# A change to a kernel

A Trainium2 kernel in raw Bass. Each change is traced through the code before it is run; then its result is given, and at the end why.

## The inputs

From the reference program:

~~~python
kernel_name = 'mk_conv_seq_d4_conv_nchw1024_f5b9f1'
~~~

The reference program's inputs, by name, type and shape:

~~~text
x: float32 [2, 1024, 64, 64]
L0_conv_w1: float32 [256, 1024, 1, 1]
L0_conv_g1: float32 [256]
L0_conv_b1: float32 [256]
L0_conv_m1: float32 [256]
L0_conv_v1: float32 [256]
L0_conv_w_off: float32 [18, 256, 3, 3]
L0_conv_b_off: float32 [18]
L0_conv_w2: float32 [256, 256, 3, 3]
L0_conv_g2: float32 [256]
L0_conv_b2: float32 [256]
L0_conv_m2: float32 [256]
L0_conv_v2: float32 [256]
L0_conv_w3: float32 [1024, 256, 1, 1]
L0_conv_g3: float32 [1024]
L0_conv_b3: float32 [1024]
L0_conv_m3: float32 [1024]
L0_conv_v3: float32 [1024]
L1_conv_w1: float32 [256, 1024, 1, 1]
L1_conv_w2: float32 [256, 256, 3, 3]
L1_conv_w3: float32 [1024, 256, 1, 1]
L1_conv_scale1: float32 [256]
L1_conv_bias1: float32 [256]
L1_conv_scale2: float32 [256]
L1_conv_bias2: float32 [256]
L1_conv_scale3: float32 [1024]
L1_conv_bias3: float32 [1024]
L2_conv_w1: float32 [256, 1024, 1, 1]
L2_conv_gn1_scale: float32 [256]
L2_conv_gn1_bias: float32 [256]
L2_conv_w_off: float32 [27, 256, 3, 3]
L2_conv_b_off: float32 [27]
L2_conv_w2: float32 [256, 256, 3, 3]
L2_conv_gn2_scale: float32 [256]
L2_conv_gn2_bias: float32 [256]
L2_conv_w3: float32 [1024, 256, 1, 1]
L2_conv_gn3_scale: float32 [1024]
L2_conv_gn3_bias: float32 [1024]
L3_conv_w_conv1: float32 [256, 1024]
L3_conv_bn1_s: float32 [256]
L3_conv_bn1_b: float32 [256]
L3_conv_wq: float32 [256, 256]
L3_conv_bnq_s: float32 [256]
L3_conv_bnq_b: float32 [256]
L3_conv_wk: float32 [256, 256]
L3_conv_bnk_s: float32 [256]
L3_conv_bnk_b: float32 [256]
L3_conv_wv: float32 [256, 256]
L3_conv_bnv_s: float32 [256]
L3_conv_bnv_b: float32 [256]
L3_conv_pos_h: float32 [256, 3, 1]
L3_conv_pos_w: float32 [256, 1, 3]
L3_conv_bnatt_s: float32 [256]
L3_conv_bnatt_b: float32 [256]
L3_conv_w_conv3: float32 [1024, 256]
L3_conv_bn3_s: float32 [1024]
L3_conv_bn3_b: float32 [1024]
~~~

## The kernel

This version passes the check below. Parts that the changes do not touch are left out, as marked.

~~~python
from contextlib import ExitStack, contextmanager
import numpy as np
import concourse.bass as bass
from concourse import mybir
ALU = mybir.AluOpType
ACT = mybir.ActivationFunctionType
AX = mybir.AxisListType
F32 = mybir.dt.float32
U32 = mybir.dt.uint32
ds = bass.ds
P = 128
NB = 2
CIN, CB = 1024, 256
KI, KB = CIN // P, CB // P
H = W = 64
FR = H + 2
PIX = H * W
TP = 512
RT = TP // W
NT = PIX // TP
SUB = TP // P
NSUB = NT * SUB
TAPS = 9
# ... lines 24 to 28 left out
UNITS = TAPS * SUB
RING = 6
# ... lines 31 to 43 left out
COLUMN, NPAR = {}, 0
# ... lines 45 to 47 left out
PRIMED = {
    "tensor": {"A_mm": 4, "B0_tr": 2, "B2_tr": 2, "C0_tr": 2, "C0_mm": 2, "C2_tr": 2, "C2_mm": 2,
               "D_c3": 8, "H_lg": 4, "H_br": 4},
    "scalar": {"A_ev": 4, "B0_tev": 2, "B2_tev": 2, "C0_ev": 2, "C2_ev": 2, "C0_h": 2, "C2_d": 2,
               "D_mid": 2, "D_ev": 2, "F_ev": 8, "G_mid": 2, "G_qev": 4, "H_mid": 2},
    "vector": {"B0_of": 2, "B2_of": 2, "C0_cmb": 40, "C2_cmb": 40, "C0_rs": 8, "C2_bs": 2,
               "D_rs": 8, "D_bs": 2, "F_bs": 8, "G_rs": 8, "G_vev": 2, "H_rs": 8, "H_pv": 4, "H_sub": 4},
# ... lines 55 to 60 stand in the diff
            return ctx.enter_context(nc.sbuf_tensor(name, shape, dt))
        sems = {}
        def sem(name):
            if name not in sems:
                sems[name] = ctx.enter_context(nc.semaphore(name))
            return sems[name]
        def settle(e):
            e.sem_inc(sem(f"settled_{e.engine.name}"), 1)
        @contextmanager
        def pairs(e, n=NT):
# ... lines 71 to 76 stand in the diff
        x1 = nc.dram_tensor("x1", (NB, CIN, PIX), F32, kind="Internal").ap()
        x2 = nc.dram_tensor("x2", (NB, CIN, PIX), F32, kind="Internal").ap()
        x3 = nc.dram_tensor("x3", (NB, CIN, PIX), F32, kind="Internal").ap()
# ... lines 80 to 83 left out
        def tile_of(a, b, t):
            return a[b].rearrange("(k p) n -> p k n", p=P)[:, :, ds(t * TP, TP)]
        hp = sb("hp", [P, KB, FR, FR])
        hq = sb("hq", [P, KB, FR, FR])
        w1s = sb("w1s", [P, KI, CB])
        w2s = sb("w2s", [P, TAPS, KB, CB])
# ... lines 90 to 92 left out
        X = [sb("X0", [P, KI, TP]), sb("X1", [P, KI, TP])]
        mid = sb("mid", [P, KB, TP])
# ... lines 95 to 132 left out
        samp = view(arena, RING * 1024, 2, SUB, CB)
        sampT = view(arena, RING * 1024 + 2048, 2, KB, TP)
# ... lines 135 to 143 left out
        ps = ctx.enter_context(nc.psum_tensor("ps", [P, 8, TP], F32))
        acc_ps = ps[:, 6:8, :].rearrange("p a (s c) -> p (a s) c", c=CB)
# ... lines 146 to 148 left out
        DER = {1: (0, KB), 2: (4, KB), 3: (8, KI)}
        def bn0(i, m):
            at, n = DER[i]
            return der[:, at + m:at + m + 1], der[:, at + n + m:at + n + m + 1]
        def inner(frame, c, t):
            return frame[:, c, ds(t * RT + 1, RT), 1:W + 1]
        def shifted(frame, c, t, tap):
            return frame[:, c, ds(t * RT + tap // 3, RT), tap % 3:tap % 3 + W]
        def rows(ap):
            return ap.rearrange("p (r w) -> p r w", w=W)
# ... lines 159 to 163 left out
        def sbias(key, m):
            s, b = SCALE_BIAS[key]
            return col(s, m), col(b, m)
        TAIL3 = {"C0": lambda m: bn0(3, m), "D": lambda m: sbias("L1_3", m),
# ... lines 168 to 170 left out
        COEF_STEPS = {"B0": 17, "B2": 20}
        def taps(ap):
            return ap.rearrange("p (k h) -> p k h", k=TAPS)
        def taps_last(ap):
            return ap.rearrange("p (k h) -> p h k", k=TAPS)
# ... lines 176 to 187 stand in the diff
            prime(sp, "sync")
            for dst, src in ((par[:, :], params), (ident[:, :], ident_d), (headstrip[:, :], headstrip_d),
# ... lines 190 to 192 left out
                sp.dma_start(dst, src).then_inc(sem("s_const"), 16)
# ... lines 194 to 198 left out
            def load_tiles(src, b, ld, freed):
                for u in range(2):
                    sp.dma_start(X[u][:, :, :], tile_of(src, b, u)).then_inc(sem(ld + str(u)), 16)
# ... lines 202 to 243 left out
                sp.wait_ge(sem("C0_c1"), b * (2 * NT) + 2 * NT)
# ... lines 245 to 280 left out
        def _(pool):
# ... lines 282 to 294 left out
                        pool.wait_ge(sem(name + "_tr"), b * NT + t0 + u + 1)
# ... lines 296 to 298 left out
            def gathers(name, bname, b):
# ... lines 300 to 302 left out
                with pairs(pool) as t0:
                    g0 = b * NT + t0
                    for u in range(2):
                        pool.wait_ge(sem(name + "_cmb"), g0 * UNITS + u * UNITS + 4)
# ... lines 307 to 309 left out
                        for n in range(UNITS):
                            k, s = divmod(n, SUB)
                            pool.wait_ge(sem(name + "_cmb"), g0 * UNITS + u * UNITS + n + 41 - RING)
                            settle(pool)
                            nc.gpsimd.indirect_dma_start(
                                out=ring[:, n % RING, :, :].rearrange("p a b -> p (a b)"), out_offset=None,
                                in_=tab_rows,
                                in_offset=bass.IndirectOffsetOnAxis(
                                    ap=idxw[:, u, s * TAPS + k:s * TAPS + k + 1], axis=1))\
# ... lines 319 to 337 stand in the diff
                gathers("C0", "B0", b)
                for i in (1, 2, 3):
                    if i == 2:
                        windows("B2", hq, b)
                        gathers("C2", "B2", b)
# ... lines 343 to 353 left out
        def _(pe):
# ... lines 355 to 364 left out
            def conv3(m, bank, src):
                for c in range(KB):
                    mm = pe.matmul(ps[:, bank, :], w3s[:, c, m * P:(m + 1) * P], src(c),
                                   start=(c == 0), stop=(c == KB - 1))
                return mm
            def phase_b(name, frame, n, b):
                def turn_offsets(g0, u):
# ... lines 372 to 374 left out
                    for s in range(SUB):
                        tr = pe.transpose(ps[:, 6 + u, s * 32:s * 32 + n],
                                          spare[0:n, u, s * P:(s + 1) * P], ident[0:n, 0:n])
                    tr.then_inc(sem(name + "_pe"), 1)
                with pairs(pe) as t0:
                    g0 = b * NT + t0
                    for u in range(2):
                        pe.wait_ge(sem(name + "_win"), g0 + u + 1)
                        pe.wait_ge(sem(name + "_tev"), g0 + u + 1)
                        for s in range(SUB):
                            for c in range(KB):
                                tr = pe.transpose(
                                    ps[:, 2 * u + s // 2, (s % 2) * CB + c * P:(s % 2) * CB + (c + 1) * P],
                                    win[:, u, c, s * P:(s + 1) * P], ident[:, :])
                        tr.then_inc(sem(name + "_tr"), 1)
                        if u == 1:
                            turn_offsets(g0, 0)
                        for k in range(TAPS):
                            for c in range(KB):
                                mm = pe.matmul(ps[0:n, 4 + u, :], woffs[:, k, c, 0:n],
                                               shifted(frame, c, t0 + u, k), start=(k == 0 and c == 0),
# ... lines 396 to 423 stand in the diff
                    if m >= 4 or banks_busy:
                        pe.wait_ge(sem(name + "_rs"), g0 * KI + u * KI + m + 5)
                    conv3(m, banks[m % 4], lambda c: mid[:, c, :]).then_inc(sem(name + "_c3"), 1)
            def next_conv1(name, g0, u, bank):
                conv1(X[u], bank, lambda k: pe.wait_ge(sem(name + "_xo"), g0 * KI + u * KI + k + 1))\
                    .then_inc(sem(name + "_c1"), 2)
# ... lines 430 to 437 left out
            def logits(g, u, j):
                k, c = divmod(j, KB)
                m = 2 * HG if k == TAPS - 1 else P
# ... lines 441 to 447 stand in the diff
            def turn_logits(g):
                pe.wait_ge(sem("H_lt"), g * 3 + 3)
                for s in range(SUB):
                    for i in range(3):
                        m = P if i < 2 else 2 * HG
                        tr = pe.transpose(ps[:, s, i * P:i * P + m], logit[i][0:m, s * P:(s + 1) * P],
                                          ident[0:m, 0:m])
                    tr.then_inc(sem("H_px"), 1)
            def first(g, t, u):
                for j in range(KB * TAPS):
                    logits(g, u, j)
                turn_logits(g)
            def step(g, t, u, more):
# ... lines 461 to 476 stand in the diff
                pe.wait_ge(sem("H_rs"), b * (NT * KI) + 8)
                with pairs(pe) as t0:
                    g0 = b * NT + t0
                    for u in range(2):
                        pe.wait_ge(sem(f"A_ld{u}"), g0 * 8 + 16)
                        pe.wait_ge(sem("A_ev"), g0 * 2 + 2 * u + 2)
                        conv1(X[u], 2 * u).then_inc(sem("A_mm"), 2)
                pe.wait_ge(sem("w_B0"), b * 16 + 16)
                pe.wait_ge(sem("A_ev"), b * (2 * NT) + 2 * NT + 4)
                phase_b("B0", hp, NOFF[0], b)
# ... lines 487 to 500 stand in the diff
                with pairs(pe) as t0:
                    g0 = b * NT + t0
                    for u in range(2):
                        pe.wait_ge(sem("D_mid"), g0 * 2 + u * 2 + 2)
                        for k in range(TAPS):
                            for c in range(KB):
                                for m in range(KB):
                                    mm = pe.matmul(ps[:, 4 + m, :], w2s[:, k, c, m * P:(m + 1) * P],
                                                   shifted(hp, c, t0 + u, k), start=(k == 0 and c == 0),
                                                   stop=(k == TAPS - 1 and c == KB - 1))
                        mm.then_inc(sem("D_mm"), 2)
                        tail("D", g0, u, g0 * 2 + u * 2 + 4, True)
                        pe.wait_ge(sem("D_ev"), g0 * 2 + u * 2 + 2)
                        pe.wait_ge(sem("D_bs"), g0 * 2 + u * 2 + 2)
                        next_conv1("D", g0, u, 6)
                norm(1, b)
                pe.wait_ge(sem("w_B2"), b * 16 + 16)
                phase_b("B2", hq, NOFF[2], b)
# ... lines 519 to 530 stand in the diff
                with pairs(pe) as t0:
                    g0 = b * NT + t0
                    for u in range(2):
                        for m in range(KI):
                            pe.wait_ge(sem("F_ev"), g0 * KI + u * KI + m + 1)
                            pe.wait_ge(sem("F_bs"), g0 * KI + u * KI + m + 1)
                            conv3(m, m, lambda c: inner(hp, c, t0 + u)).then_inc(sem("F_mm"), 1)
                pe.wait_ge(sem("F_ev"), b * (NT * KI) + NT * KI + 8)
# ... lines 539 to 562 left out
        def _(act):
# ... lines 564 to 566 left out
            def turn_b(name, b):
                with pairs(act) as t0:
                    g0 = b * NT + t0
                    for u in range(2):
                        act.wait_ge(sem(name + "_tr"), g0 + u + 3)
                        act.wait_ge(sem(name + "_ttf"), g0 + u + 1)
                        for i in range(2):
                            last = nc.scalar.activation(
# ... lines 575 to 613 stand in the diff
                    last = nc.scalar.activation(frame[:, c, 1:H + 1, 1:W + 1], frame[:, c, 1:H + 1, 1:W + 1],
# ... lines 615 to 626 stand in the diff
                    keep_logits(g, i)
                exps(g)
# ... lines 629 to 651 stand in the diff
                    for u in range(2):
                        act.wait_ge(sem("A_mm"), g0 * 2 + 2 * u + 6)
                        for m in range(KB):
                            s, t = bn0(1, m)
# ... lines 656 to 676 stand in the diff
                        act.wait_ge(sem("D_mm"), g0 * 2 + u * 2 + 2)
                        act.wait_ge(sem("D_c3"), g0 * KI + u * KI + 8)
                        for m in range(KB):
# ... lines 680 to 686 stand in the diff
                                .then_inc(sem("D_ev"), 1)
                act.wait_ge(sem("D_ev"), b * (2 * NT) + 2 * NT + 2)
                normalise(1, hq, b)
                turn_b("B2", b)
# ... lines 691 to 704 stand in the diff
                with pairs(act) as t0:
                    g0 = b * NT + t0
                    for u in range(2):
                        act.wait_ge(sem("F_xf"), g0 + u + 1)
                        for m in range(KI):
                            act.wait_ge(sem("F_mm"), g0 * KI + u * KI + m + 1)
                            nc.scalar.activation(X[u][:, m, :], ps[:, m, :], ACT.Copy)\
                                .then_inc(sem("F_ev"), 1)
                        act.wait_ge(sem("F_ev"), g0 * KI + u * KI + KI + 8)
                        act.dma_start(tile_of(yb, b, t0 + u), X[u][:, :, :]).then_inc(sem(f"F_st{u}"), 16)
                act.wait_ge(sem("N_st"), b * 3 + 3)
# ... lines 716 to 722 stand in the diff
                            nc.scalar.activation(mid[:, m, :], ps[:, m, :], ACT.Relu, bias=t, scale=s)\
                                .then_inc(sem("G_mid"), 1)
                        for j in range(2):
                            for m in range(KB):
                                act.wait_ge(sem("G_qk"), g0 * 6 + u * 6 + 2 * j + m + 1)
                                s, t = sbias(("bnq", "bnk")[j], m)
                                dst = inner(hp, m, t0 + u) if j else rows(qb[:, m, ds((t0 + u) * TP, TP)])
                                nc.scalar.activation(dst, rows(ps[:, 2 + 2 * j + m, :]), ACT.Relu,
                                                     bias=t, scale=s).then_inc(sem("G_qev"), 1)
# ... lines 732 to 734 left out
        def _(dve):
            prime(dve, "vector")
            nc.vector.memset(arena[:, 0:TABLE // (P * 17)], 0.0).then_inc(sem("s_zero"), 1)
            nc.vector.memset(hp[:, :, :, :], 0.0).then_inc(sem("s_pads"), 1)
# ... lines 739 to 797 left out
            def offsets(name, li, n, b):
                with pairs(dve) as t0:
                    g0 = b * NT + t0
                    for u in range(2):
                        dve.wait_ge(sem(name + "_cm"), g0 + u + 1)
                        nc.vector.tensor_scalar(spare[0:n, u, :], ps[0:n, 4 + u, :], boffs[0:n, li:li + 1],
                                                None, ALU.add).then_inc(sem(name + "_ot"), 1)
                        dve.wait_ge(sem(name + "_pe"), g0 + u + 1)
                        nc.vector.tensor_copy(
# ... lines 807 to 849 stand in the diff
                def link(ins):
# ... lines 851 to 854 left out
                for c in range(n):
                    last = nc.vector.bn_aggr(mv[:, c, :], stats[:, c, :, :].rearrange("p t s -> p (t s)"))
                last.then_inc(sem("N_mv"), 1)
# ... lines 858 to 868 left out
                link(nc.vector.tensor_tensor(gns[:, 0, 0:n], gnt[:, 2, 0:n], par[:, sc:sc + n], ALU.mult))
                link(nc.vector.tensor_tensor(gnt[:, 3, 0:n], ps[:, 0, 0:n], gns[:, 0, 0:n], ALU.mult))
# ... lines 871 to 915 stand in the diff
                    product(g, t, u, j)
                less_max(g)
                sums(g)
# ... lines 919 to 964 stand in the diff
                with pairs(dve) as t0:
                    g0 = b * NT + t0
                    for u in range(2):
# ... lines 968 to 973 left out
                        for m in range(KB):
                            dve.wait_ge(sem("G_qk"), g0 * 6 + u * 6 + 4 + m + 1)
                            s, t = sbias("bnv", m)
                            nc.vector.tensor_scalar(inner(hq, m, t0 + u), rows(ps[:, 6 + m, :]), s, t,
                                                    ALU.mult, ALU.add).then_inc(sem("G_vev"), 1)
# ... lines 979 to 1038 left out
~~~

## The check

Each version is built for the chip and then run in the instruction-level simulator with its race detector on. The run must end, and the outputs must be finite and agree with the reference within bounds. A version can fail by a data race, a semaphore race, a deadlock, NaN or inf, wrong values, a read of memory that it has not written, or a refusal by the build. The simulator fills memory that was never written with NaN and refuses most reads of bytes that still belong to an earlier tile. The race detector takes semaphore waits and drains, with what follows from them, as order. Queue order serves between TensorE's matmuls and transposes, except in the row-tile case below; on another engine it does not order a compute instruction's write after an earlier compute instruction's read, whatever the distance. It also counts as data races, when nothing orders them, two engines on one PSUM bank and 32-partition quadrant, reads included; two matmuls from different row tiles of one tiling mode into one bank and quadrant; and two Pool instructions in which different Q7 cores both read or both write the same 16 partitions, the cores being counted from each operand's start partition. A wait on an engine's compute instruction covers its earlier compute instructions. Most reads of SBUF or PSUM bytes last written under another tensor's name are refused, padding included.

## Change 1, to the kernel above

~~~diff
--- before.py
+++ after.py
@@ -55,6 +55,18 @@
     "gpsimd": {"H_ac": 2},
     "sync": {"B0_ttf": 2, "B2_ttf": 2, "F_xf": 2},
 }
+class Tile:
+    def __init__(self, base, off=0, per=1):
+        self.base, self.off, self.per = base, off, per
+    def __sub__(self, n):
+        return Tile(self.base, self.off - n)
+    def next(self):
+        return Tile(self.base, self.off + 1)
+    def __mul__(self, per):
+        return Tile(self.base, self.off, per)
+    def __add__(self, n):
+        at = self.base * self.per if self.per > 1 else self.base
+        return at + (self.off * self.per + n)
 def build(nc, x, w1, w2, w3, woff, boff, wqkv, params, pos, ident_d, headstrip_d, gmat_d, grid_d, out):
     with ExitStack() as ctx:
         def sb(name, shape, dt=F32):
@@ -71,6 +83,11 @@
             settle(e)
             with e.Fori(0, n // 2) as i:
                 yield i * 2
+        @contextmanager
+        def once(e, b):
+            settle(e)
+            with e.Fori(0, 1) as i:
+                yield b * NT + i
         def prime(e, engine):
             for name, n in PRIMED[engine].items():
                 e.sem_inc(sem(name), n)
@@ -176,12 +193,23 @@
         def heads(ap, s):
             return ap[:, s, :].rearrange("p (a h) -> p a h", a=1).broadcast_to([P, TAPS, HEADS])
         def attention(e, b, first, step):
-            first(b * NT, 0, 0)
+            with once(e, b) as g0:
+                first(Tile(g0), 0, 0)
             with pairs(e, NT - 2) as t0:
                 for u in range(2):
-                    step(b * NT + t0 + u, t0 + u, u, True)
-            step(b * NT + (NT - 2), NT - 2, 0, True)
-            step(b * NT + (NT - 1), NT - 1, 1, False)
+                    step(Tile(b * NT + t0 + u), t0 + u, u, True)
+            for u in range(2):
+                with once(e, b) as g0:
+                    step(Tile(g0, NT - 2 + u), NT - 2 + u, u, u == 0)
+        def deformable(e, b, step, drain):
+            for t in range(2):
+                with once(e, b) as g0:
+                    step(Tile(g0, t), t, t, t)
+            with pairs(e, NT - 2) as t0:
+                for u in range(2):
+                    step(Tile(b * NT + t0 + (2 + u)), t0 + (2 + u), u, 2)
+            with once(e, b) as g0:
+                drain(Tile(g0, NT), NT, 0)
         block = ctx.enter_context(nc.Block())
         @block.sync
         def _(sp):
@@ -319,19 +347,19 @@
                                 .then_inc(sem(name + f"_g{n % RING}"), 16)
             def first(g, t, u):
                 for s in range(SUB):
-                    pool.wait_ge(sem("H_rc"), g * 4 + s + 1)
+                    pool.wait_ge(sem("H_rc"), g * 4 + (s + 1))
                     nc.gpsimd.tensor_tensor(taps(lg[:, s, :]), taps(lg[:, s, :]), heads(rmx, s), ALU.mult)\
                         .then_inc(sem("H_at"), 1)
             def step(g, t, u, more):
                 for k in range(1, TAPS):
                     for c in range(KB):
                         i = (k - 1) * KB + c
-                        pool.wait_ge(sem("H_pv"), g * 18 + k * KB + c + 1 + 4)
-                        pool.wait_ge(sem("H_ac"), g * 16 + i + 1)
+                        pool.wait_ge(sem("H_pv"), g * 18 + (k * KB + c + 1 + 4))
+                        pool.wait_ge(sem("H_ac"), g * 16 + (i + 1))
                         nc.gpsimd.tensor_tensor(acc_v[:, c, :], acc_v[:, c, :],
                                                 vprod[:, i % 4, :], ALU.add).then_inc(sem("H_ac"), 1)
                 if more:
-                    first(g + 1, t + 1, 1 - u)
+                    first(g.next(), t + 1, 1 - u)
             with pool.Fori(0, NB) as b:
                 pool.wait_ge(sem("A_ev"), b * (2 * NT) + 2 * NT + 4)
                 windows("B0", hp, b)
@@ -396,28 +424,66 @@
                                                stop=(k == TAPS - 1 and c == KB - 1))
                         mm.then_inc(sem(name + "_cm"), 1)
                     turn_offsets(g0, 1)
-            def deform(name, g0, u):
+            def deform(name, g, u, single, prev, before0, after):
                 def turn(k):
                     K = u * TAPS + k
-                    pe.wait_ge(sem(name + "_cmb"), g0 * UNITS + u * UNITS + 4 * k + 4 + 40)
-                    pe.wait_ge(sem(name + "_ev"), g0 * TAPS + K + 1)
+                    pe.wait_ge(sem(name + "_cmb"), g * UNITS + (4 * k + 4 + 40))
+                    pe.wait_ge(sem(name + "_ev"), g * TAPS + (k + (2 if single else 1)))
                     for c in range(KB):
                         for s in range(SUB):
-                            tr = pe.transpose(ps[:, 2 * (K % 2) + c, s * P:(s + 1) * P],
+                            tr = pe.transpose(ps[:, (0 if single else 2 * (K % 2)) + c, s * P:(s + 1) * P],
                                               samp[:, K % 2, s, c * P:(c + 1) * P], ident[:, :])
                     tr.then_inc(sem(name + "_tr"), 1)
-                turn(0)
                 for k in range(TAPS):
-                    if k + 1 < TAPS:
-                        turn(k + 1)
-                    K = u * TAPS + k
-                    pe.wait_ge(sem(name + "_ev"), g0 * TAPS + K + 3)
-                    for c in range(KB):
-                        for m in range(KB):
-                            mm = pe.matmul(ps[:, 4 + m, :], w2s[:, k, c, m * P:(m + 1) * P],
-                                           sampT[:, K % 2, c, :], start=(k == 0 and c == 0),
-                                           stop=(k == TAPS - 1 and c == KB - 1))
-                    mm.then_inc(sem(name + "_mm"), 1)
+                    turn(k)
+                    if k == 0:
+                        if prev:
+                            conv2(name, g - 1, 1 - u, TAPS - 1)
+                        continue
+                    if k == 1:
+                        before0()
+                    conv2(name, g, u, k - 1)
+                    after(k - 1)
+            def conv2(name, g, u, k):
+                pe.wait_ge(sem(name + "_ev"), g * TAPS + (k + 3))
+                for c in range(KB):
+                    for m in range(KB):
+                        mm = pe.matmul(ps[:, 4 + m, :], w2s[:, k, c, m * P:(m + 1) * P],
+                                       sampT[:, (u * TAPS + k) % 2, c, :], start=(k == 0 and c == 0),
+                                       stop=(k == TAPS - 1 and c == KB - 1))
+                mm.then_inc(sem(name + "_mm"), 1)
+            def tail0(g, u, k):
+                if k == 0:
+                    pe.wait_ge(sem("C0_mid"), g * 2 + 2)
+                    pe.wait_ge(sem("C0_h"), g * 2 + 2)
+                for m in (2 * k, 2 * k + 1):
+                    if m < KI:
+                        if m >= 2:
+                            pe.wait_ge(sem("C0_rs"), g * KI + (m - 1 + 8))
+                        conv3(m, 2 + m % 2, lambda c: mid[:, c, :]).then_inc(sem("C0_c3"), 1)
+                    elif m < 2 * KI:
+                        j = m - KI
+                        pe.wait_ge(sem("C0_xo"), g * KI + (j + 1))
+                        for i in range(KB):
+                            mm = pe.matmul(ps[:, 2 + i, :], w1s[:, j, i * P:(i + 1) * P], X[u][:, j, :],
+                                           start=(j == 0), stop=(j == KI - 1))
+                        if j == KI - 1:
+                            mm.then_inc(sem("C0_c1"), 2)
+            def step0(g, t, u, prev):
+                deform("C0", g, u, True, prev,
+                       lambda: pe.wait_ge(sem("C0_mid"), g * 2 + 0) if prev else None,
+                       lambda k: tail0(g - 1, 1 - u, k) if prev else None)
+            def drain0(g, t, u):
+                conv2("C0", g - 1, 1, TAPS - 1)
+                for k in range(KI):
+                    tail0(g - 1, 1, k)
+            def step2(g, t, u, prev):
+                def before0():
+                    pe.wait_ge(sem("C2_d"), g * 2 + 2)
+                    pe.wait_ge(sem("C2_bs"), g * 2 + 2)
+                deform("C2", g, u, False, prev, before0, lambda k: None)
+            def drain2(g, t, u):
+                conv2("C2", g - 1, 1, TAPS - 1)
             def tail(name, g0, u, mid_count, banks_busy, banks=(0, 1, 2, 3)):
                 pe.wait_ge(sem(name + "_mid"), mid_count)
                 for m in range(KI):
@@ -441,7 +507,7 @@
                 at = P - HG - (k % 4) * 2 * HG - c * HG
                 if j == 0:
                     pe.wait_ge(sem("H_sub"), g * 4 + 4)
-                pe.wait_ge(sem("H_pd"), g * 18 + j + 1)
+                pe.wait_ge(sem("H_pd"), g * 18 + (j + 1))
                 pe.matmul(ps[0:m, k // 4, :], headstrip[:, at:at + m], kprod[:, (u * 18 + j) % 4, :],
                           start=(k % 4 == 0 and c == 0), stop=(c == KB - 1 and (k % 4 == 3 or k == TAPS - 1)))\
                     .then_inc(sem("H_lg"), 1)
@@ -461,16 +527,16 @@
                 pe.wait_ge(sem("H_rs"), g * KI + 8)
                 for j in range(KB * TAPS):
                     if more:
-                        logits(g + 1, 1 - u, j)
+                        logits(g.next(), 1 - u, j)
                     J = u * 18 + j
-                    pe.wait_ge(sem("H_wd"), g * 18 + j + 1)
-                    pe.wait_ge(sem("H_pv"), g * 18 + j + 1)
+                    pe.wait_ge(sem("H_wd"), g * 18 + (j + 1))
+                    pe.wait_ge(sem("H_pv"), g * 18 + (j + 1))
                     for s in range(SUB):
                         tr = pe.transpose(ps[:, 4 + J % 4, s * P:(s + 1) * P],
                                           wide[:, J % 4, s, :], ident[:, :])
                     tr.then_inc(sem("H_br"), 1)
                 if more:
-                    turn_logits(g + 1)
+                    turn_logits(g.next())
                 tail("H", g, 0, g * 2 + 4, False, (4, 5, 6, 7))
             with pe.Fori(0, NB) as b:
                 pe.wait_ge(sem("w_A"), b * 16 + 16)
@@ -487,14 +553,7 @@
                 pe.wait_ge(sem("w_C0"), b * 48 + 48)
                 pe.wait_ge(sem("B0_tev"), b * NT + NT + 2)
                 pe.wait_ge(sem("B0_of"), b * NT + NT + 2)
-                with pairs(pe) as t0:
-                    g0 = b * NT + t0
-                    for u in range(2):
-                        pe.wait_ge(sem("C0_rs"), g0 * KI + u * KI + 8)
-                        pe.wait_ge(sem("C0_h"), g0 * 2 + u * 2 + 2)
-                        deform("C0", g0, u)
-                        tail("C0", g0, u, g0 * 2 + u * 2 + 2, False)
-                        next_conv1("C0", g0, u, 4)
+                deformable(pe, b, step0, drain0)
                 pe.wait_ge(sem("w_D"), b * 48 + 48)
                 pe.wait_ge(sem("C0_h"), b * (2 * NT) + 2 * NT + 2)
                 pe.wait_ge(sem("C0_rs"), b * (NT * KI) + NT * KI + 8)
@@ -519,12 +578,7 @@
                 pe.wait_ge(sem("w_C2"), b * 16 + 16)
                 pe.wait_ge(sem("B2_tev"), b * NT + NT + 2)
                 pe.wait_ge(sem("B2_of"), b * NT + NT + 2)
-                with pairs(pe) as t0:
-                    g0 = b * NT + t0
-                    for u in range(2):
-                        pe.wait_ge(sem("C2_d"), g0 * 2 + u * 2 + 2)
-                        pe.wait_ge(sem("C2_bs"), g0 * 2 + u * 2 + 2)
-                        deform("C2", g0, u)
+                deformable(pe, b, step2, drain2)
                 norm(2, b)
                 pe.wait_ge(sem("w_F"), b * 16 + 16)
                 pe.wait_ge(sem("N2_ok"), b + 1)
@@ -575,39 +629,76 @@
                                 tt[:, u, 2 * i:2 * i + 2, :].rearrange("p s c -> p (s c)"),
                                 ps[:, 2 * u + i, :], ACT.Copy)
                         last.then_inc(sem(name + "_tev"), 1)
-            def deform(name, g0, u):
-                def turned(k):
-                    K = u * TAPS + k
-                    act.wait_ge(sem(name + "_tr"), g0 * TAPS + K + 3)
-                    act.wait_ge(sem(name + "_mm"), g0 * TAPS + K + 1)
-                    for c in range(KB):
-                        last = nc.scalar.activation(sampT[:, K % 2, c, :], ps[:, 2 * (K % 2) + c, :], ACT.Copy)
-                    last.then_inc(sem(name + "_ev"), 1)
-                act.wait_ge(sem(name + "_cst"), g0 + u + 1)
+            def turned(name, g, u, k):
+                K = u * TAPS + k
+                act.wait_ge(sem(name + "_tr"), g * TAPS + (k + 3))
+                act.wait_ge(sem(name + "_mm"), g * TAPS + (k + 1))
+                for c in range(KB):
+                    bank = c + (0 if name == "C0" else 2 * (K % 2))
+                    last = nc.scalar.activation(sampT[:, K % 2, c, :], ps[:, bank, :], ACT.Copy)
+                last.then_inc(sem(name + "_ev"), 1)
+            def deform(name, g, u, prev, after):
+                act.wait_ge(sem(name + "_cst"), g * 1 + 1)
                 for k in range(TAPS):
                     for s in range(SUB):
                         n = k * SUB + s
-                        N = u * UNITS + n
-                        act.wait_ge(sem(name + f"_g{n % RING}"),
-                                    g0 * (UNITS // RING * 16) + (N // RING) * 16 + 16)
+                        act.wait_ge(sem(name + f"_g{n % RING}"), g * (UNITS // RING * 16) + ((n // RING) * 16 + 16))
                         if n % 2 == 0:
-                            act.wait_ge(sem(name + "_cmb"), g0 * UNITS + N + 38)
+                            act.wait_ge(sem(name + "_cmb"), g * UNITS + (n + 38))
                         nc.scalar.activation(acc_ps[:, n % 4, :], ring[:, n % RING, 0, :], ACT.Copy,
                                              scale=coefw[:, u, 0, s * TAPS + k:s * TAPS + k + 1])\
                             .then_inc(sem(name + "_mul"), 1)
                     if k:
-                        turned(k - 1)
-                turned(TAPS - 1)
-            def finish(name, g0, u, dst, b, t, buf=None):
-                X_ = X[u if buf is None else buf]
-                for m in range(KI):
-                    act.wait_ge(sem(name + "_rs"), g0 * KI + u * KI + m + 9)
+                        turned(name, g, u, k - 1)
+                    elif prev:
+                        turned(name, g - 1, 1 - u, TAPS - 1)
+                    after(k)
+            def finish(name, g, u, dst, b, t, ms=range(KI)):
+                for m in ms:
+                    act.wait_ge(sem(name + "_rs"), g * KI + (m + 9))
                     bias = TAIL3[name](m)[1] if name != "G" else gns[:, 1, m:m + 1]
-                    nc.scalar.activation(X_[:, m, :], X_[:, m, :], ACT.Relu, bias=bias)\
+                    nc.scalar.activation(X[u][:, m, :], X[u][:, m, :], ACT.Relu, bias=bias)\
                         .then_inc(sem(name + "_xo"), 1)
-                act.wait_ge(sem(name + "_xo"), g0 * KI + u * KI + KI)
-                act.dma_start(tile_of(dst, b, t), X_[:, :, :])\
-                    .then_inc(sem(name + f"_xst{u if buf is None else buf}"), 16)
+                if ms[-1] == KI - 1:
+                    act.wait_ge(sem(name + "_xo"), g * KI + KI)
+                    act.dma_start(tile_of(dst, b, t), X[u][:, :, :]).then_inc(sem(name + f"_xst{u}"), 16)
+            def mid0(g):
+                act.wait_ge(sem("C0_mm"), g * TAPS + (TAPS + 2))
+                for m in range(KB):
+                    s, t = bn0(2, m)
+                    nc.scalar.activation(mid[:, m, :], ps[:, 4 + m, :], ACT.Relu, bias=t, scale=s)\
+                        .then_inc(sem("C0_mid"), 1)
+            def h1(g, t):
+                act.wait_ge(sem("C0_c1"), g * 2 + 2)
+                for m in range(KB):
+                    s, t_ = sbias("L1_1", m)
+                    nc.scalar.activation(inner(hp, m, t), rows(ps[:, 2 + m, :]), ACT.Relu,
+                                         bias=t_, scale=s).then_inc(sem("C0_h"), 1)
+            def step0(g, t, u, prev, b):
+                def after(k):
+                    if k == 0 and prev == 2:
+                        h1(g - 2, t - 2)
+                    if k == 1 and prev:
+                        mid0(g - 1)
+                    if 3 <= k < 7 and prev:
+                        finish("C0", g - 1, 1 - u, x1, b, t - 1, range(2 * k - 6, 2 * k - 4))
+                deform("C0", g, u, prev, after)
+            def drain0(g, t, u, b):
+                turned("C0", g - 1, 1, TAPS - 1)
+                h1(g - 2, t - 2)
+                mid0(g - 1)
+                finish("C0", g - 1, 1, x1, b, t - 1)
+                h1(g - 1, t - 1)
+            def conv2_out(g, t):
+                act.wait_ge(sem("C2_mm"), g * TAPS + (TAPS + 2))
+                for m in range(KB):
+                    nc.scalar.activation(inner(hp, m, t), rows(ps[:, 4 + m, :]), ACT.Copy)\
+                        .then_inc(sem("C2_d"), 1)
+            def step2(g, t, u, prev):
+                deform("C2", g, u, prev, lambda k: conv2_out(g - 1, t - 1) if k == 1 and prev else None)
+            def drain2(g, t, u):
+                turned("C2", g - 1, 1, TAPS - 1)
+                conv2_out(g - 1, t - 1)
             def normalise(i, frame, b):
                 act.wait_ge(sem("N_st"), b * 3 + i)
                 for c in range(KB):
@@ -615,12 +706,12 @@
                                                 ACT.Relu, bias=gns[:, 1, c:c + 1], scale=gns[:, 0, c:c + 1])
                 last.then_inc(sem(f"N{i}_ok"), 1)
             def keep_logits(g, i):
-                act.wait_ge(sem("H_lg"), g * 18 + min(8 * i + 8, 18) + 4)
+                act.wait_ge(sem("H_lg"), g * 18 + (min(8 * i + 8, 18) + 4))
                 m = P if i < 2 else 2 * HG
                 nc.scalar.activation(logit[i], ps[0:m, i, :], ACT.Copy).then_inc(sem("H_lt"), 1)
             def exps(g):
                 for s in range(SUB):
-                    act.wait_ge(sem("H_sub"), g * 4 + s + 1 + 4)
+                    act.wait_ge(sem("H_sub"), g * 4 + (s + 1 + 4))
                     nc.scalar.activation(lg[:, s, :], lg[:, s, :], ACT.Exp).then_inc(sem("H_ex"), 1)
             def first(g, t, u, b):
                 for i in range(3):
@@ -629,23 +720,23 @@
             def step(g, t, u, more, b):
                 act.wait_ge(sem("H_at"), g * 4 + 4)
                 for j in range(KB * TAPS):
-                    act.wait_ge(sem("H_br"), g * 18 + j + 1)
+                    act.wait_ge(sem("H_br"), g * 18 + (j + 1))
                     nc.scalar.activation(
                         wide[:, (u * 18 + j) % 4, :, :].rearrange("p s (h d) -> p s h d", d=HD),
                         lg[:, :, j * HG:(j + 1) * HG].rearrange("p s (h a) -> p s h a", a=1)
                         .broadcast_to([P, SUB, HG, HD]), ACT.Copy).then_inc(sem("H_wd"), 1)
                     if more and j % 8 == 1 and j > 8:
-                        keep_logits(g + 1, j // 8 - 1)
+                        keep_logits(g.next(), j // 8 - 1)
                 if more:
-                    keep_logits(g + 1, 2)
+                    keep_logits(g.next(), 2)
                 for c in range(KB):
-                    act.wait_ge(sem("H_ac"), g * 16 + 14 + c + 1 + 2)
+                    act.wait_ge(sem("H_ac"), g * 16 + (14 + c + 1 + 2))
                     s, t_ = sbias("bnatt", c)
                     nc.scalar.activation(mid[:, c, :], acc_v[:, c, :], ACT.Relu, bias=t_, scale=s)\
                         .then_inc(sem("H_mid"), 1)
                 if more:
-                    exps(g + 1)
-                finish("H", g, 0, out, b, t, u)
+                    exps(g.next())
+                finish("H", g, u, out, b, t)
             with act.Fori(0, NB) as b:
                 with pairs(act) as t0:
                     g0 = b * NT + t0
@@ -656,21 +747,8 @@
                             nc.scalar.activation(inner(hp, m, t0 + u), rows(ps[:, 2 * u + m, :]), ACT.Relu,
                                                  bias=t, scale=s).then_inc(sem("A_ev"), 1)
                 turn_b("B0", b)
-                with pairs(act) as t0:
-                    g0 = b * NT + t0
-                    for u in range(2):
-                        deform("C0", g0, u)
-                        act.wait_ge(sem("C0_mm"), g0 * TAPS + u * TAPS + TAPS + 2)
-                        for m in range(KB):
-                            s, t = bn0(2, m)
-                            nc.scalar.activation(mid[:, m, :], ps[:, 4 + m, :], ACT.Relu,
-                                                 bias=t, scale=s).then_inc(sem("C0_mid"), 1)
-                        finish("C0", g0, u, x1, b, t0 + u)
-                        act.wait_ge(sem("C0_c1"), g0 * 2 + u * 2 + 2)
-                        for m in range(KB):
-                            s, t = sbias("L1_1", m)
-                            nc.scalar.activation(inner(hp, m, t0 + u), rows(ps[:, 4 + m, :]), ACT.Relu,
-                                                 bias=t, scale=s).then_inc(sem("C0_h"), 1)
+                deformable(act, b, lambda g, t, u, prev: step0(g, t, u, prev, b),
+                           lambda g, t, u: drain0(g, t, u, b))
                 with pairs(act) as t0:
                     g0 = b * NT + t0
                     for u in range(2):
@@ -680,7 +758,7 @@
                             s, t = sbias("L1_2", m)
                             nc.scalar.activation(mid[:, m, :], ps[:, 4 + m, :], ACT.Relu,
                                                  bias=t, scale=s).then_inc(sem("D_mid"), 1)
-                        finish("D", g0, u, x2, b, t0 + u)
+                        finish("D", Tile(g0, u), u, x2, b, t0 + u)
                         act.wait_ge(sem("D_c1"), g0 * 2 + u * 2 + 2)
                         for m in range(KB):
                             nc.scalar.activation(inner(hq, m, t0 + u), rows(ps[:, 6 + m, :]), ACT.Copy)\
@@ -691,14 +769,7 @@
                 act.wait_ge(sem("B2_of"), b * NT + NT + 2)
                 nc.scalar.activation(tmp[:, 8, :].rearrange("p (t k) -> p t k", k=TAPS), offs[:, :, 18:27],
                                      ACT.Exp, scale=-1.0).then_inc(sem("B2_ex"), 1)
-                with pairs(act) as t0:
-                    g0 = b * NT + t0
-                    for u in range(2):
-                        deform("C2", g0, u)
-                        act.wait_ge(sem("C2_mm"), g0 * TAPS + u * TAPS + TAPS + 2)
-                        for m in range(KB):
-                            nc.scalar.activation(inner(hp, m, t0 + u), rows(ps[:, 4 + m, :]), ACT.Copy)\
-                                .then_inc(sem("C2_d"), 1)
+                deformable(act, b, step2, drain2)
                 act.wait_ge(sem("C2_d"), b * (2 * NT) + 2 * NT + 2)
                 normalise(2, hp, b)
                 act.wait_ge(sem("s_spend"), b * 4 + 2)
@@ -716,7 +787,7 @@
                 with pairs(act) as t0:
                     g0 = b * NT + t0
                     for u in range(2):
-                        finish("G", g0, u, x3, b, t0 + u)
+                        finish("G", Tile(g0, u), u, x3, b, t0 + u)
                         act.wait_ge(sem("G_c1"), g0 * 2 + u * 2 + 2)
                         for m in range(KB):
                             s, t = sbias("bn1", m)
@@ -807,43 +878,47 @@
                             offs[:, ds((t0 + u) * SUB, SUB), 0:n],
                             ps[:, 6 + u, 0:SUB * 32].rearrange("p (s n) -> p s n", n=32)[:, :, 0:n])\
                             .then_inc(sem(name + "_of"), 1)
-            def deform(name, bname, g0, t, u):
+            def deform(name, g, t, u, after):
                 nc.vector.tensor_copy(coefw[:, u, :, :], coef[:, :, ds(t * UNITS, UNITS)])\
                     .then_inc(sem(name + "_cst"), 1)
-                dve.wait_ge(sem(name + "_cst"), g0 + u + 1)
+                dve.wait_ge(sem(name + "_cst"), g * 1 + 1)
                 for n0 in range(0, UNITS, 2):
                     k = n0 // SUB
-                    K = u * TAPS + k
                     for j in (1, 2, 3):
                         for n in (n0, n0 + 1):
                             s = n % SUB
-                            N = u * UNITS + n
                             if j == 1 and n == n0:
-                                dve.wait_ge(sem(name + "_mul"), g0 * UNITS + N + 2)
-                            elif j == 1:
-                                pass
-                            else:
-                                dve.wait_ge(sem(name + "_ch2"),
-                                            g0 * (2 * UNITS) + (u * UNITS + n0) * 2 + 2 * (j - 2) + (n - n0) + 1)
+                                dve.wait_ge(sem(name + "_mul"), g * UNITS + (n + 2))
+                            elif j > 1:
+                                dve.wait_ge(sem(name + "_ch2"), g * (2 * UNITS) + (n0 * 2 + 2 * (j - 2) + (n - n0) + 1))
                             if j == 3 and n % SUB == 0:
-                                dve.wait_ge(sem(name + "_tr"), g0 * TAPS + K + 1)
-                            dst = acc_ps[:, n % 4, :] if j < 3 else samp[:, K % 2, s, :]
+                                dve.wait_ge(sem(name + "_tr"), g * TAPS + (k + 1))
+                            dst = acc_ps[:, n % 4, :] if j < 3 else samp[:, (u * TAPS + k) % 2, s, :]
                             nc.vector.scalar_tensor_tensor(
                                 dst, ring[:, n % RING, j, :],
                                 coefw[:, u, j, s * TAPS + k:s * TAPS + k + 1], acc_ps[:, n % 4, :],
                                 ALU.mult, ALU.add)\
                                 .then_inc(sem(name + ("_ch2" if j < 3 else "_cmb")), 1)
-            def residual(name, g0, u, ms=range(KI), buf=None):
-                X_, bank = (X[u], 0) if buf is None else (X[buf], 4)
-                if ms[0] == 0 and buf is None:
-                    dve.wait_ge(sem(name + f"_ld{u}"), g0 * 8 + 16)
-                elif ms[0] == 0:
-                    dve.wait_ge(sem(name + f"_ld{buf}"), (g0 - buf) * 8 + 16)
+                    if n0 % SUB:
+                        after(k)
+            def residual(name, g, u, banks, ms=range(KI)):
+                if ms[0] == 0:
+                    dve.wait_ge(sem(name + f"_ld{u}"), (g - u) * 8 + 16)
                 for m in ms:
-                    dve.wait_ge(sem(name + "_c3"), g0 * KI + u * KI + m + 1 + (8 if name == "D" else 0))
-                    nc.vector.scalar_tensor_tensor(X_[:, m, :], ps[:, bank + m % 4, :], TAIL3[name](m)[0],
-                                                   X_[:, m, :], ALU.mult, ALU.add)\
+                    dve.wait_ge(sem(name + "_c3"), g * KI + (m + 1 + (8 if name == "D" else 0)))
+                    nc.vector.scalar_tensor_tensor(X[u][:, m, :], ps[:, banks[m % len(banks)], :],
+                                                   TAIL3[name](m)[0], X[u][:, m, :], ALU.mult, ALU.add)\
                         .then_inc(sem(name + "_rs"), 1)
+            def step0(g, t, u, prev):
+                deform("C0", g, t, u, lambda k: residual("C0", g - 1, 1 - u, (2, 3), range(2 * k - 4, 2 * k - 2))
+                       if prev and 2 <= k < 6 else None)
+            def drain0(g, t, u):
+                residual("C0", g - 1, 1, (2, 3))
+            def step2(g, t, u, prev):
+                deform("C2", g, t, u, lambda k: tile_stats("C2_d", 4, "C2", g - 1, t - 1, KB)
+                       if prev and k == 1 else None)
+            def drain2(g, t, u):
+                tile_stats("C2_d", 4, "C2", g - 1, t - 1, KB)
             def norm(i, b):
                 n, _, params_of = GN[i]
                 count = [0]
@@ -871,45 +946,45 @@
                 nc.vector.tensor_tensor(gns[:, 1, 0:n], par[:, bi:bi + n], gnt[:, 3, 0:n], ALU.subtract)\
                     .then_inc(sem("N_st"), 1)
                 assert count[0] == GN_STEPS
-            def tile_stats(read, banks, name, g0, t, u, n):
+            def tile_stats(read, banks, name, g, t, n):
                 for m in range(n):
-                    dve.wait_ge(sem(read), (g0 + u) * n + m + 1 + PRIMED["scalar"][read])
+                    dve.wait_ge(sem(read), g * n + (m + 1 + PRIMED["scalar"][read]))
                     nc.vector.bn_stats(stats[:, m, ds(t, 1), :].rearrange("p a s -> p (a s)"),
                                        ps[:, banks + m, :]).then_inc(sem(name + "_bs"), 1)
             def product(g, t, u, j):
                 k, c = divmod(j, KB)
-                dve.wait_ge(sem("H_lg"), g * 18 + j + 1)
+                dve.wait_ge(sem("H_lg"), g * 18 + (j + 1))
                 nc.vector.scalar_tensor_tensor(
                     rows(kprod[:, (u * 18 + j) % 4, :]), shifted(hp, c, t, k), posk[:, c, k:k + 1],
                     rows(qb[:, c, ds(t * TP, TP)]), ALU.add, ALU.mult).then_inc(sem("H_pd"), 1)
             def weigh(g, t, u, j):
                 k, c = divmod(j, KB)
-                dve.wait_ge(sem("H_br"), g * 18 + j + 1 + 4)
+                dve.wait_ge(sem("H_br"), g * 18 + (j + 1 + 4))
                 if k == 0:
-                    dve.wait_ge(sem("H_mid"), g * 2 + c + 1)
+                    dve.wait_ge(sem("H_mid"), g * 2 + (c + 1))
                     dst = acc_v[:, c, :]
                 else:
                     i = (k - 1) * KB + c
-                    dve.wait_ge(sem("H_ac"), g * 16 + max(i - 3, 0) + 2)
+                    dve.wait_ge(sem("H_ac"), g * 16 + (max(i - 3, 0) + 2))
                     dst = vprod[:, i % 4, :]
                 nc.vector.tensor_tensor(rows(dst), rows(ps[:, 4 + (u * 18 + j) % 4, :]),
                                         shifted(hq, c, t, k), ALU.mult).then_inc(sem("H_pv"), 1)
             def less_max(g):
                 for s in range(SUB):
-                    dve.wait_ge(sem("H_px"), g * 4 + s + 1)
+                    dve.wait_ge(sem("H_px"), g * 4 + (s + 1))
                     nc.vector.tensor_reduce(mx[:, s, :], taps_last(ps[:, s, 0:TAPS * HEADS]), AX.X, ALU.max)\
                         .then_inc(sem("H_ch"), 1)
                 for s in range(SUB):
-                    dve.wait_ge(sem("H_ch"), g * 8 + s + 1)
+                    dve.wait_ge(sem("H_ch"), g * 8 + (s + 1))
                     nc.vector.tensor_tensor(taps(lg[:, s, :]), taps(ps[:, s, 0:TAPS * HEADS]),
                                             heads(mx, s), ALU.subtract).then_inc(sem("H_sub"), 1)
             def sums(g):
                 for s in range(SUB):
-                    dve.wait_ge(sem("H_ex"), g * 4 + s + 1)
+                    dve.wait_ge(sem("H_ex"), g * 4 + (s + 1))
                     nc.vector.tensor_reduce(smx[:, s, :], taps_last(lg[:, s, :]), AX.X, ALU.add)\
                         .then_inc(sem("H_ch"), 1)
                 for s in range(SUB):
-                    dve.wait_ge(sem("H_ch"), g * 8 + 4 + s + 1)
+                    dve.wait_ge(sem("H_ch"), g * 8 + (4 + s + 1))
                     nc.vector.reciprocal(rmx[:, s, :], smx[:, s, :]).then_inc(sem("H_rc"), 1)
             def first(g, t, u):
                 for j in range(KB * TAPS):
@@ -919,46 +994,35 @@
             def step(g, t, u, more):
                 for j in range(KB * TAPS + 1):
                     if more and j < KB * TAPS:
-                        product(g + 1, t + 1, 1 - u, j)
+                        product(g.next(), t + 1, 1 - u, j)
                     if j:
                         weigh(g, t, u, j - 1)
                 if more:
-                    less_max(g + 1)
-                residual("H", g, 0, range(0, 4), u)
+                    less_max(g.next())
+                residual("H", g, u, (4, 5, 6, 7), range(0, 4))
                 if more:
-                    sums(g + 1)
-                residual("H", g, 0, range(4, KI), u)
+                    sums(g.next())
+                residual("H", g, u, (4, 5, 6, 7), range(4, KI))
             with dve.Fori(0, NB) as b:
                 offsets("B0", 0, NOFF[0], b)
                 coefficients("B0", NOFF[0], b)
+                deformable(dve, b, step0, drain0)
                 with pairs(dve) as t0:
                     g0 = b * NT + t0
                     for u in range(2):
-                        deform("C0", "B0", g0, t0 + u, u)
-                        residual("C0", g0, u)
-                with pairs(dve) as t0:
-                    g0 = b * NT + t0
-                    for u in range(2):
-                        residual("D", g0, u)
-                        tile_stats("D_ev", 6, "D",
-                                   g0, t0 + u, u, KB)
+                        residual("D", Tile(g0, u), u, (0, 1, 2, 3))
+                        tile_stats("D_ev", 6, "D", Tile(g0, u), t0 + u, KB)
                 dve.wait_ge(sem("D_bs"), b * (2 * NT) + 2 * NT + 2)
                 norm(1, b)
                 offsets("B2", 1, NOFF[2], b)
                 coefficients("B2", NOFF[2], b)
-                with pairs(dve) as t0:
-                    g0 = b * NT + t0
-                    for u in range(2):
-                        deform("C2", "B2", g0, t0 + u, u)
-                        tile_stats("C2_d", 4,
-                                   "C2", g0, t0 + u, u, KB)
+                deformable(dve, b, step2, drain2)
                 dve.wait_ge(sem("C2_bs"), b * (2 * NT) + 2 * NT + 2)
                 norm(2, b)
                 with pairs(dve) as t0:
                     g0 = b * NT + t0
                     for u in range(2):
-                        tile_stats("F_ev", 0,
-                                   "F", g0, t0 + u, u, KI)
+                        tile_stats("F_ev", 0, "F", Tile(g0, u), t0 + u, KI)
                 dve.wait_ge(sem("F_bs"), b * (KI * NT) + KI * NT + 8)
                 norm(3, b)
                 dve.wait_ge(sem("N_st"), b * 3 + 3)
~~~

### Trace

1. Hunks in order.
   - `Tile`, `once`, `deformable`: symbolic tile numbers, one-trip loops, head/steady/drain structure.
   - Pool `first`/`step`: only regrouped counts on `H_*`.
   - PE: `deform` now turns into banks 0,1 for C0 (`single`) and banks 0-3 for C2. `conv2` uses banks 4,5. New `tail0` puts both conv3 and the next conv1 into banks 2,3. The old C0 block with `tail` (banks 0-3) and `next_conv1` (bank 4) goes.
   - ACT: `turned`, `finish` with `ms`, `mid0`, `h1` (reads banks 2,3), steps and drains.
   - DVE: `deform` with `after`, `residual` with a bank list, `tile_stats` taking a tile, steps and drains.

2. `Tile` arithmetic. `g * 36 + n` gives base*36 + off*36 + n. With b=1 and off=7, `once` yields base 8, so the tile is 15 and the count is 540+n. `g - 1` lowers off by one. `(g - u) * 8 + 16` for tile 3, u=1 gives 32, which is two loads of 16 on that buffer. `g * 1 + 1` has per=1 and gives base+off+1. The arithmetic holds.

3. Does the single pair of transpose banks reuse too early? `C0_ev` starts at 2. Turn k waits `g * TAPS + (k + 2)`, which is met once turned(k-1) is complete. Tile 0, k=0: 2, the priming. k=1: 3, after turned(0). Tile 1, k=0: 11, after turned(8) of tile 0. ACT runs that one inside the next tile through `elif prev`, after its four new multiplies. Those need the gathers and old combinations, not turn(0) of the new tile. Banks 0,1 are ordered and no cycle appears. C2 alternates bank pairs and waits k+1, met by turned(k-2), as needed.

4. `samp` and `sampT`. DVE waits `C0_tr` at 9g+k+1 with 2 primed, so turn k-2 is complete before its `samp` half is rewritten. ACT waits `C0_mm` at 9g+k+1, so conv2 of k-2 is complete before `sampT` is rewritten. conv2(k) waits `_ev` at 9g+k+3, which is turned(k). Parity follows u*9+k, so tile 0 tap 8 (half 0) is followed by tile 1 tap 0 (K=9, half 1). These are closed.

5. Could `before0` with `g * 2 + 0` pass too early? `C0_mid` is absent from `PRIMED`. For tile 1 the wait is 2, both `mid0` activations of tile 0, so banks 4,5 are read before conv2(0) restarts them. `mid` itself is rewritten by `mid0(g)` only after `C0_mm` reaches 9g+11. That last conv2 follows all of `tail0` of tile g-1 on PE, so the earlier conv3 reads are covered. The zero is right.

6. Entry of `tail0` into banks 2,3. At k=0 it waits `C0_h` at 2g'+2 for its tile g'. With 2 primed that means h1 of g'-1 is done. For g'=0 the priming meets it. For g'=1, handled in tile 2, ACT runs h1(0) in `after(0)` under `prev == 2`. It waits for `C0_c1`, which PE finished in tile 1. The drain runs h1 for tiles 6 and 7. No cycle, and bank entry is guarded.

7. The conv3 part. For m >= 2 PE waits `C0_rs` at 8g'+m+7, with 8 primed:
   - m=2 needs 9: residual 0 done, bank 2 free.
   - m=5 needs 12: residuals 0 to 3 done.
   - m=6 needs 13: residual 4 done, bank 2 free.
   - m=7 needs 14: residual 5 done, bank 3 free.

   After that conv3(6) lies in bank 2 and conv3(7) in bank 3. DVE reads them through `banks[m % len(banks)]` with banks (2, 3).

8. The hand-over to conv1. At k=4, m=8 gives j=0 and PE executes `pe.wait_ge(sem("C0_xo"), g * KI + (j + 1))`, then `pe.matmul(ps[:, 2 + i, :], ... start=(j == 0)` for i=0,1, into banks 2 and 3. Question: is residual 6 and 7 complete by then? `C0_xo` is not primed. Its first increment for the tile comes from `finish` m=0, which waits `C0_rs` at 8g'+9, residual 0 only. So `xo` >= 8g'+1 implies residual 0. The last `rs` wait on PE implies residual 5. Neither covers 6 or 7.

9. Does the interleaving with the next tile supply the order? In tile 1, `after(4)` runs in loop trip k=5, behind turn(5) and conv2(4). turn(5) waits `C0_cmb` at 36+24+40=100, the combination n=23. On DVE, `after(5)` runs once n0=22 is finished, and residuals 6 and 7 are called there (range(2*5-4, 2*5-2)). They stand behind the very combination that PE waited for, so that wait does not cover them. conv2(4) waits `C0_ev` at 9+7=16, turned(4). ACT runs that in trip 5 after muls up to n=23. The ACT wait there, `C0_cmb` at 36+22+38=96, reaches combination n=19, again before the residuals. `finish` 0,1 stand in ACT's trip 3. No path reaches residual 6 or 7.

10. The drain has even less. `drain0` runs conv3(6), conv3(7), then conv1 j=0 with only `xo` 8g'+1 between. DVE starts residual 6 at `C0_c3` 8g'+7 and residual 7 at 8g'+8. The latter fires when conv3(7) completes, just as PE goes on to bank 2 and then bank 3. The old code sent conv1 to bank 4 by `next_conv1("C0", g0, u, 4)` while conv3 used banks 0-3, so it never needed this wait. The Trainium skill's PSUM page says two engines on one bank and quadrant at once collide, a TensorE write against a VectorE read included, and that the hardware does not arbitrate. Here both touch all 128 partitions of bank 2 or 3, at the same bytes.

11. Remaining places. `h1` waits `C0_c1` at 2g+2, after conv1's last j, so its reads are ordered. `X[1-u]` is read by conv1 j after `xo` j+1, so those operands are ready. C2: `conv2_out` waits `C2_mm` 9g+11, `tile_stats` waits `C2_d` with its 2 primed, and `before0` waits both at 2g+2 before banks 4,5 restart. H and F only change spelling. The SP loads of `X` and the stores' gates are partly left out, so nothing is concluded from them. No unmeetable wait was found.

12. Weighing. The unordered pair is conv1 j=0 in banks 2,3 against DVE residuals 6,7. It is present for every C0 tile, first in the step for t=1, whatever the timing. Wrong values could follow where PE overwrites first, but the missing order is what the race detector would meet first. Expected: a data race on PSUM banks 2 or 3.

Verdict before the run: it fails with a data race (chance of passing: 4 in 100).

### Result

The version failed with a data race.

~~~text
PsumBankConflict: PSUM bank conflict (core 0): PE WRITE(ps) and the earlier DVE READ(ps) both use PSUM bank 2, partitions 0-31, and nothing orders them: the earlier instruction is DVE instruction #247 and engine PE is only synchronized with DVE instructions through #246.
Prior Instruction I-11291 : DVE TensorScalarPtr wait:S[C0_c3]>=R[DVE_tmp_11288] out=[dt.float32@X0_set+3072:[[4096, 128], [1, 512]]] in=[dt.float32@ps_set+1024:[[4096, 128], [1, 512]], dt.float32@der_set+14:[[40, 128], [1, 1]], dt.float32@X0_set+3072:[[4096, 128], [1, 512]]] op0=AluOpType.mult reverse0=False op1=AluOpType.add reverse1=False apply_transpose=False is_tensor_scalar_addr=False is_scalar_tensor_tensor=True is_tensor_tensor_scan=False negate_second_output=False  update:S[C0_rs]++1
Current Instruction I-3212 :  PE Matmult wait:S[C0_xo]>=R[PE_tmp_3209] out=[dt.float32@ps_set+1024:[[4096, 128], [1, 512]]] in=[dt.float32@X0_set:[[4096, 128], [1, 512]], dt.float32@w1s_set:[[2048, 128], [1, 128]]] start_tensor_calc=True stop_tensor_calc=False tile_size=(128, 128) tile_position=(0, 0) 
~~~

## Trying a fix

Step 8 found it. In the message, `X0_set+3072` is row m=6 and `ps_set+1024` is bank 2: DVE #247 is residual 6, while PE, ordered only through #246, starts conv1 j=0. Residual 7 in bank 3 needs the same order.

~~~diff
--- before.py
+++ after.py
@@ -464,4 +464,6 @@
                     elif m < 2 * KI:
                         j = m - KI
+                        if j == 0:
+                            pe.wait_ge(sem("C0_rs"), g * KI + (KI + 8))
                         pe.wait_ge(sem("C0_xo"), g * KI + (j + 1))
                         for i in range(KB):
~~~

With 8 primed, the count 8g+16 means residual 7 of that tile has finished, so both banks are free. The risk is a deadlock: PE waits in trip 5, after turn(5), and DVE reaches residuals 6 and 7 behind combination 23, needing only conv3(6) and conv3(7) from trip 4. The next `C0_rs` increment needs a later conv3. In the drain DVE has no other work. A second fault at left-out load gates remains possible. Chance of passing: 87 in 100.

The patched version passed the check.

The pass confirms that waiting for residual 7 orders banks 2 and 3 before conv1 without a deadlock in the simulator; the patched version was not run on a chip. The patch cures the fault. It gives up an overlap: the write of bank 2 also waits for residual 7, which reads bank 3. The move to two shared banks stays, and the printed code shows no other place to mend.

## Why change 1 failed

The deciding rule is in the Trainium skill's PSUM page: two engines on one bank and quadrant must be kept apart. By that page a TensorE write against a VectorE read raises `PSUM_COLLISION` when they overlap, and conv1 could also overwrite unread sums. A chip is exposed too (not run). In the passing kernel conv1 went to banks 4 and 5, while conv3 used banks 0 to 3.

The trace in hindsight. The forecast was right, and by the real cause. Step 8 decided it, with step 7's count of `C0_rs` and step 9's finding that turn(5) reaches only the combination in front of residual 6. The instance in the message uses X0, so it belongs to a step with u=1, not to the drain of step 10, which works on X1. Step 11 is too broad where it says that H only changes spelling: `attention` also puts the first call and the last two steps into one-trip loops through `once`; the fault does not depend on this. The pass of the patched version supports, for the simulator only, the checks in steps 3 to 6 and the left-out SP load gates on which step 11 concluded nothing.

To carry over. When a pipelining change moves a later matmul into PSUM banks that an earlier stage still drains, see that a wait orders the matmul after the last read of each bank and quadrant that it writes, through the reader's semaphore, through a later compute instruction of the reader's engine, through an explicit drain of that engine, or through anything that has waited for one of these. A wait on a downstream result that depends only on the first read does not cover the last.
